# Rebalancing the two MoE routing groups from 10/6 to 9/7 batches, with earlier first routing and delayed second-group scatters

A Trainium2 kernel in raw Bass, reviewed for correctness before it was run.

## The reference

~~~python
import numpy as np
import jax
import jax.numpy as jnp
def _softmax(x, axis=-1):
    return jax.nn.softmax(x, axis=axis)
def _gelu(x):
    return jax.nn.gelu(x, approximate=True)
def _silu(x):
    return jax.nn.silu(x)
def _sigmoid(x):
    return jax.nn.sigmoid(x)
def _layernorm(x, axis=-1, eps=1e-05):
    m = jnp.mean(x, axis=axis, keepdims=True)
    v = jnp.var(x, axis=axis, keepdims=True)
    return (x - m) / jnp.sqrt(v + eps)
def _scatter_add(tgt, idx, src, axis=0):
    return tgt.at[idx].add(src)
def _segment_sum(src, seg, n):
    return jax.ops.segment_sum(src, seg, n)
kernel_name = 'mk_hybrid_d1_jaxref_r8_07c625'
def setup_inputs(seed: int=0):
    np.random.seed(seed)
    _w = jnp.asarray
    def _L0_attn_a_setup():
        import jax, jax.numpy as jnp
        import numpy as np
        B, M, D = (8, 256, 128)
        def _rope_tables(m, d):
            i = jnp.arange(d // 2, dtype=jnp.float32)
            theta = jnp.power(jnp.float32(10000.0), -2.0 * (i - 1.0) / d)
            ang = jnp.arange(m, dtype=jnp.float32)[:, None] * theta[None, :]
            return (jnp.cos(ang), jnp.sin(ang))
        def _rotate(t, cos, sin):
            te, to = (t[..., 0::2], t[..., 1::2])
            re = te * cos + to * sin
            ro = -te * sin + to * cos
            return jnp.stack([re, ro], axis=-1).reshape(t.shape)
        key = jax.random.key(seed)
        kx, kq, kk, kv = jax.random.split(key, 4)
        x = jax.random.normal(kx, (B, M, D), dtype=jnp.float32)
        wq = jax.random.normal(kq, (D, D), dtype=jnp.float32) * 0.02
        wk = jax.random.normal(kk, (D, D), dtype=jnp.float32) * 0.02
        wv = jax.random.normal(kv, (D, D), dtype=jnp.float32) * 0.02
        return {'x': x, 'wq': wq, 'wk': wk, 'wv': wv}
    _L0_attn_a_in = _L0_attn_a_setup()
    def _L0_attn_b_setup():
        import jax, jax.numpy as jnp
        import numpy as np
        import math
        B, T, C = (2, 256, 128)
        H, DK, DV = (16, 64, 64)
        key = jax.random.key(seed)
        ks = jax.random.split(key, 5)
        x = jax.random.normal(ks[0], (B, T, C), dtype=jnp.float32)
        w_q = jax.random.normal(ks[1], (H, DK, C), dtype=jnp.float32) / math.sqrt(C)
        w_k = jax.random.normal(ks[2], (H, DK, C), dtype=jnp.float32) / math.sqrt(C)
        w_v = jax.random.normal(ks[3], (H, DV, C), dtype=jnp.float32) / math.sqrt(C)
        w_o = jax.random.normal(ks[4], (H * DV, C), dtype=jnp.float32) / math.sqrt(C)
        return {'x': x, 'w_q': w_q, 'w_k': w_k, 'w_v': w_v, 'w_o': w_o}
    _L0_attn_b_in = _L0_attn_b_setup()
    def _L0_ffn_setup():
        import jax, jax.numpy as jnp
        import numpy as np
        B, S, D, F, E = (4, 256, 128, 512, 8)
        key = jax.random.key(seed)
        ks = jax.random.split(key, 7)
        s1 = 1.0 / np.sqrt(D)
        s2 = 1.0 / np.sqrt(F)
        x = jax.random.normal(ks[0], (B, S, D), dtype=jnp.float32)
        W1 = jax.random.uniform(ks[1], (E, D, F), jnp.float32, -s1, s1)
        b1 = jax.random.uniform(ks[2], (E, F), jnp.float32, -s1, s1)
        W2 = jax.random.uniform(ks[3], (E, F, D), jnp.float32, -s2, s2)
        b2 = jax.random.uniform(ks[4], (E, D), jnp.float32, -s2, s2)
        Wr = jax.random.uniform(ks[5], (D, E), jnp.float32, -s1, s1)
        br = jax.random.uniform(ks[6], (E,), jnp.float32, -s1, s1)
        return {'x': x, 'W1': W1, 'b1': b1, 'W2': W2, 'b2': b2, 'Wr': Wr, 'br': br}
    _L0_ffn_in = _L0_ffn_setup()
    _d = {'L0_attn_a_x': _L0_attn_a_in['x'], 'L0_attn_a_wq': _L0_attn_a_in['wq'], 'L0_attn_a_wk': _L0_attn_a_in['wk'], 'L0_attn_a_wv': _L0_attn_a_in['wv'], 'L0_attn_b_w_q': _L0_attn_b_in['w_q'], 'L0_attn_b_w_k': _L0_attn_b_in['w_k'], 'L0_attn_b_w_v': _L0_attn_b_in['w_v'], 'L0_attn_b_w_o': _L0_attn_b_in['w_o'], 'L0_ffn_W1': _L0_ffn_in['W1'], 'L0_ffn_b1': _L0_ffn_in['b1'], 'L0_ffn_W2': _L0_ffn_in['W2'], 'L0_ffn_b2': _L0_ffn_in['b2'], 'L0_ffn_Wr': _L0_ffn_in['Wr'], 'L0_ffn_br': _L0_ffn_in['br']}
    _x0 = _d['L0_attn_a_x']
    _d['L0_attn_a_x'] = jax.random.normal(jax.random.fold_in(jax.random.key(seed), 1), (16, 256, 128), dtype=_x0.dtype)
    del _x0
    return _d
def reference(L0_attn_a_x, L0_attn_a_wq, L0_attn_a_wk, L0_attn_a_wv, L0_attn_b_w_q, L0_attn_b_w_k, L0_attn_b_w_v, L0_attn_b_w_o, L0_ffn_W1, L0_ffn_b1, L0_ffn_W2, L0_ffn_b2, L0_ffn_Wr, L0_ffn_br):
    def _L0_attn_a_ref(x, wq, wk, wv):
        import jax, jax.numpy as jnp
        import numpy as np
        B, M, D = (8, 256, 128)
        def _rope_tables(m, d):
            i = jnp.arange(d // 2, dtype=jnp.float32)
            theta = jnp.power(jnp.float32(10000.0), -2.0 * (i - 1.0) / d)
            ang = jnp.arange(m, dtype=jnp.float32)[:, None] * theta[None, :]
            return (jnp.cos(ang), jnp.sin(ang))
        def _rotate(t, cos, sin):
            te, to = (t[..., 0::2], t[..., 1::2])
            re = te * cos + to * sin
            ro = -te * sin + to * cos
            return jnp.stack([re, ro], axis=-1).reshape(t.shape)
        b, m, d = x.shape
        q = x @ wq.T
        k = x @ wk.T
        v = x @ wv.T
        cos, sin = _rope_tables(m, d)
        qr = _rotate(q, cos, sin)
        kr = _rotate(k, cos, sin)
        scale = 1.0 / jnp.sqrt(jnp.float32(d))
        scores = jnp.einsum('bqd,bkd->bqk', qr, kr) * scale
        attn = jax.nn.softmax(scores, axis=-1)
        return jnp.einsum('bqk,bkd->bqd', attn, v)
    def _L0_attn_b_ref(x, w_q, w_k, w_v, w_o):
        import jax, jax.numpy as jnp
        import numpy as np
        import math
        B, T, C = (2, 256, 128)
        H, DK, DV = (16, 64, 64)
        dk = w_q.shape[1]
        q = jnp.einsum('ntc,hdc->nhtd', x, w_q)
        k = jnp.einsum('ntc,hdc->nhtd', x, w_k)
        v = jnp.einsum('ntc,hdc->nhtd', x, w_v)
        a = jnp.einsum('nhtd,nhsd->nhts', q, k) / jnp.sqrt(jnp.asarray(dk, x.dtype))
        t = a.shape[-1]
        mask = jnp.arange(t)[:, None] < jnp.arange(t)[None, :]
        a = jnp.where(mask[None, None], jnp.asarray(-jnp.inf, a.dtype), a)
        a = jax.nn.softmax(a, axis=-1)
        y = jnp.einsum('nhts,nhsd->nthd', a, v)
        y = y.reshape(y.shape[0], y.shape[1], -1)
        return y @ w_o
    def _L0_ffn_ref(x, W1, b1, W2, b2, Wr, br):
        import jax, jax.numpy as jnp
        import numpy as np
        B, S, D, F, E = (4, 256, 128, 512, 8)
        b, s, d = x.shape
        e = Wr.shape[1]
        logits = x @ Wr + br
        idx = jnp.argmax(logits, axis=-1)
        probs = jax.nn.softmax(logits, axis=-1)
        gates = jnp.take_along_axis(probs, idx[..., None], axis=-1)[..., 0]
        xf = x.reshape(-1, d)
        idxf = idx.reshape(-1)
        gf = gates.reshape(-1)
        out = jnp.zeros_like(xf)
        for ei in range(e):
            h = jax.nn.gelu(xf @ W1[ei] + b1[ei], approximate=False)
            y = h @ W2[ei] + b2[ei]
            mask = (idxf == ei).astype(xf.dtype)
            out = out + y * (gf * mask)[:, None]
        return out.reshape(b, s, d)
    x = L0_attn_a_x
    x = x + _L0_attn_a_ref(_layernorm(x, axis=-1), L0_attn_a_wq, L0_attn_a_wk, L0_attn_a_wv)
    x = x + _L0_ffn_ref(_layernorm(x, axis=-1), L0_ffn_W1, L0_ffn_b1, L0_ffn_W2, L0_ffn_b2, L0_ffn_Wr, L0_ffn_br)
    x = x + _L0_attn_b_ref(_layernorm(x, axis=-1), L0_attn_b_w_q, L0_attn_b_w_k, L0_attn_b_w_v, L0_attn_b_w_o)
    x = x + _L0_ffn_ref(_layernorm(x, axis=-1), L0_ffn_W1, L0_ffn_b1, L0_ffn_W2, L0_ffn_b2, L0_ffn_Wr, L0_ffn_br)
    return x
_drawn_inputs = setup_inputs
def setup_inputs(seed=0):
    import zlib
    import numpy as np
    out = dict(_drawn_inputs(seed))
    spreads = {}
    factors = {'L0_attn_a_wq': 8.0, 'L0_attn_a_wk': 8.0, 'L0_ffn_b1': 5.938, 'L0_ffn_b2': 4.257}
    for name, (base, spread) in spreads.items():
        noise = np.random.default_rng([zlib.crc32(name.encode()), seed]).standard_normal(out[name].shape)
        drawn = base * np.exp(spread * noise) if base else spread * noise
        out[name] = jnp.asarray(drawn.astype(out[name].dtype))
    for name, factor in factors.items():
        out[name] = (out[name] * factor).astype(out[name].dtype)
    return out
~~~

## The kernel before

This version passed the check below.

Parts that the change does not touch are left out, as marked.

~~~python
from contextlib import ExitStack
import numpy as np
import concourse.bass as bass
from concourse import mybir
F32 = mybir.dt.float32
F32R = mybir.dt.float32r
BF16 = mybir.dt.bfloat16
I32 = mybir.dt.int32
ALU = mybir.AluOpType
ACT = mybir.ActivationFunctionType
AX = mybir.AxisListType
P = 128
NB, M, D = 16, 256, 128
TPB = M // P
NT = NB * TPB
H, DK = 16, 64
NPAIR = H // 2
E, F = 8, 512
FC = F // P
GROUPS = 2
GBS = (10, 6)
GB0 = (0, GBS[0])
GTS = tuple(n * TPB for n in GBS)
GT0 = (0, GTS[0])
NJS = tuple(n + E - 1 for n in GTS)
NJ0 = (0, NJS[0])
GT, NJ = max(GTS), max(NJS)
NL = sum(NJS)
DI = D + 1
NONE = GT * P
W1W = F + FC
W2W = FC * D + D
RING = 4
EPS = 1e-5
SCALE_A = float(1.0 / np.sqrt(np.float32(D)))
SCALE_B = float(1.0 / np.sqrt(np.float32(DK)))
MASKED, HIGHEST = -3.0e38, 3.4e38
LENT = NL - 3 - NJS[0]
XCHUNKS = ((0, 4), (4, None))
C_ID, C_UP, C_ONE = 0, P, 2 * P
C_ZERO, C_MASK = 3 * P, 4 * P
C_E8 = 5 * P
C_SCAN = C_E8 + E
C_TILE = C_SCAN + E * sum(GTS)
C_W = C_TILE + NJ * E
def one_pass(ap):
    return ap.bitcast(F32R)
def ds(i, n=1):
    return bass.ds(i, n)
def fixed(v):
    return isinstance(v, int)
def wait(eng, sem, value):
    if not fixed(value) or value > 0:
        eng.wait_ge(sem, value)
def turns(eng, body, first, last, n=2):
    assert first % n == 0 and last % n == 0
    with eng.Fori(first // n, last // n) as turn:
        for u in range(n):
            body(turn * n + u, u)
def peeled(body, first, last, n=2):
    for s in range(first, last):
        body(s, s % n)
VW = M
S_BANKS = ((0, 1), (2, 0), (1, 2), (0, 1), (2, 0), (1, 2), (0, 1), (0, 2))
T_BANKS, QK_BANK, OUT_BANK, AV_BANK = (3, 4), 5, 6, 7
def expert_steps(eng, step, first=0, beside=None):
    second, tail = NJS[0] // RING * RING, NL // RING * RING
    peeled(step, first, 2 * RING, RING)
    turns(eng, step, 2 * RING, second, RING)
    peeled(step, second, second + RING, RING)
    turns(eng, step, second + RING, tail, RING)
    for s in range(tail, NL + 5):
        step(s, s % RING)
        if beside is not None and NL <= s < NL + 4:
            beside(s - NL)
def batches(k):
    return NB * (k // GROUPS) + GB0[k % GROUPS] + GBS[k % GROUPS]
def has(b, n=NB):
    return not fixed(b) or 0 <= b < n
def build(nc, ids, x, wqk_a, wv_a, rope, w_q, w_k, wv_b, w_o, W1, b1t, W2, b2, Wr, br, cst, out):
    ctx = ExitStack()
    with ctx:
        def sb(name, shape, dt=F32):
            return ctx.enter_context(nc.sbuf_tensor(name, shape, dt))
        def sem(name):
            return ctx.enter_context(nc.semaphore(name))
        xs_dram = [nc.dram_tensor(f"xs_dram{k}", [P * NJS[k % GROUPS], DI], F32, kind="Internal").ap() for k in range(4)]
        yt_dram = [nc.dram_tensor(f"yt_dram{k}", [NONE + P * NJ, D], F32, kind="Internal").ap() for k in range(4)]
        X = sb("X", [P, NT, D])
        CST = sb("CST", [P, C_W])
        ident = CST[:, C_ID:C_ID + P]
        upperb = sb("upperb", [P, P], BF16)
        onesb = sb("onesb", [P, P], BF16)
        half = sb("half", [P, TPB])
        WQK = sb("WQK", [P, 4, D])
        WVA = sb("WVA", [P, D])
        ROPE = sb("ROPE", [P, 2, 2 * M])
        WQKh, WQKl = (sb(n, [P, 2, H * DK]) for n in ("WQKh", "WQKl"))
        WVBh, WVBl = (sb(n, [P, H * DK]) for n in ("WVBh", "WVBl"))
        WO = sb("WO", [P, NPAIR, D])
        W1S = sb("W1S", [P, E, W1W])
        W2S = sb("W2S", [P, E, W2W])
        WRS = sb("WRS", [P, E])
        BRS = sb("BRS", [P, E])
        LN = {}
        for n in "AFB":
            LN[n] = {
                "stats": sb(f"stats{n}", [P, 2, TPB, 6]), "mv": sb(f"mv{n}", [P, 2, TPB, 2]),
                "var": sb(f"var{n}", [P, 2, TPB]), "rstd": sb(f"rstd{n}", [P, 2, TPB]),
                "out": LN["A"]["out"] if n == "B" else sb(f"ln{n}", [P, 2, TPB, D]),
                "s_stats": sem(f"ln{n}_stats"), "s_mv": sem(f"ln{n}_mv"), "s_var": sem(f"ln{n}_var"),
                "s_rstd": sem(f"ln{n}_rstd"), "s_out": sem(f"ln{n}_out"),
            }
        TOK = sb("TOK", [P, NT, DI])
        XY = sb("XY", [P, NL, DI])
        lent = XY[:, NJS[0]:NL, :].rearrange("p j d -> p (j d)")
        xs1 = sb("xs1", [P, 2, D])
        w1b1 = sb("w1b1", [P, 2, W1W])
# ... lines 119 to 132 left out
        WQKB = yT[:, 0].rearrange("p a m -> p (a m)").rearrange("p (a c) -> p a c", a=2)
        WVB = pb.rearrange("p a b -> p (a b)")[:, 0:H * DK]
# ... lines 135 to 138 left out
        LG = sb("LG", [P, NT, E])
        GATE = sb("GATE", [P, NT])
        IDS = sb("IDS", [P, NT + NJ], I32)
        POS = sb("POS", [P, NT], I32)
        TE = sb("TE", [P, NL], I32)
# ... lines 144 to 165 left out
        PS = ctx.enter_context(nc.psum_tensor("PS", [P, 8, 512], F32))
# ... lines 167 to 181 left out
        returned, lent_returned = [sem(f"returned{k}") for k in range(4)], sem("lent_returned")
        f_in, f_xT_ps, f_xT, f_w, f_h_ps, f_gelu, f_y_ps, f_y = (
            sem("f_" + n) for n in ("in", "xT_ps", "xT", "w", "h_ps", "gelu", "y_ps", "y"))
        b_wh, b_wl = (sem(n) for n in ("b_wh", "b_wl"))
# ... lines 186 to 193 left out
        def _(sp):
# ... lines 195 to 218 left out
            for k in range(4):
                g = k % GROUPS
                xsv = xs_dram[k].rearrange("(p j) d -> p j d", p=P)
                sp.wait_ge(scattered[k], 16 * GTS[g])
                for c, (j0, j1) in enumerate(XCHUNKS):
                    j1 = NJS[g] if j1 is None else j1
                    sp.dma_start(XY[:, NJ0[g] + j0:NJ0[g] + j1, :], xsv[:, j0:j1, :]).then_inc(xs_in[k][c], 16)
                if k % 2 == 1:
                    for kk in (k - 1, k):
                        sp.wait_ge(returned[kk], 16 * (NJS[kk % GROUPS] - (LENT if kk == 1 else 0)))
                        if kk == 1:
                            sp.wait_ge(lent_returned, 16 * LENT)
                        t0, gt = GT0[kk % GROUPS], GTS[kk % GROUPS]
                        ytv = yt_dram[kk][0:gt * P, :].rearrange("(t p) d -> p t d", p=P)
                        for q in range(gt // 4) if kk == 3 else (0,):
                            a, b = (4 * q, 4 * q + 4) if kk == 3 else (0, gt)
                            sp.dma_start(TOK[:, t0 + a:t0 + b, 0:D], ytv[:, a:b, :]).then_inc(
                                last_gathered[q] if kk == 3 else gathered[kk], 16)
            ov = out.rearrange("b (t p) d -> p (b t) d", p=P)
            for q in range(8):
# ... lines 239 to 242 left out
        def _(pool):
            nc.gpsimd.memset(XY[:, 0:NJ, 0:D], 0.0).then_inc(s_zero, 1)
            pool.wait_ge(s_ids, 16)
            nc.gpsimd.tensor_copy(XY[:, 0:NJ, D].bitcast(I32), IDS[:, NT:NT + NJ]).then_inc(s_zero, 1)
            nc.gpsimd.tensor_copy(TOK[:, :, D].bitcast(I32), IDS[:, 0:NT]).then_inc(s_zero, 1)
            pool.wait_ge(s_castb, 1)
            def rstd(ln, n, slot):
                pool.wait_ge(ln["s_var"], n + 1)
                nc.gpsimd.tensor_tensor(ln["rstd"][:, slot, :], ln["var"][:, slot, :], half[:, :],
                                        ALU.pow).then_inc(ln["s_rstd"], 1)
# ... lines 253 to 256 left out
                    in_=TOK[:, tile, :], in_offset=None).then_inc(scattered[k], 16)
            def before_scatters(k):
                pool.wait_ge(r_step, STEPS * (k + 1))
                pool.wait_ge(r_tok, batches(k))
                pool.wait_ge(s_xs0, 64)
            def give_back(k):
                for j in range(NJS[k % GROUPS]):
                    if k == 1 and j == LENT:
                        attn_b(0, 0)
                    tile = NJ0[k % GROUPS] + j
                    pool.wait_ge(f_y, NL * (k // GROUPS) + tile + 1)
                    nc.gpsimd.indirect_dma_start(
                        out=yt_dram[k],
                        out_offset=bass.IndirectOffsetOnAxis(ap=XY[:, tile, D:DI].bitcast(I32), axis=0),
                        in_=XY[:, tile, 0:D], in_offset=None).then_inc(
                            lent_returned if k == 1 and j < LENT else returned[k], 16)
            def attn_a(s, u):
                if has(s):
                    rstd(LN["A"], s, u)
                if has(s - 4):
                    rstd(LN["F"], s - 4, u)
                b = s - 1
                if has(b):
                    pool.wait_ge(a_qks, b + 1)
                    wait(pool, a_rope, b)
                    if fixed(b) and b == 0:
                        pool.wait_ge(s_wa, 48)
                    nc.gpsimd.tensor_tensor(rot[:, 1, :], qks[:, :], ROPE[:, 1, :], ALU.mult).then_inc(a_sin, 1)
            peeled(attn_a, 0, 8)
            turns(pool, attn_a, 8, 14)
            for s in range(14, NB + 5):
                attn_a(s, s % 2)
                if s == 16:
                    before_scatters(0)
                for t in range(4 * (s - 16), min(4 * (s - 15), GTS[0])) if s >= 16 else ():
                    scatter(0, t)
            before_scatters(1)
            for t in range(GTS[1]):
                scatter(1, t)
            def attn_b(s, u, more=None):
                hb, fb = s - 1, s - 2
                for p in range(NPAIR):
                    b, pair = (hb, p - 1) if p >= 1 else (fb, NPAIR - 1)
                    if p == 3 and has(s):
                        rstd(LN["B"], s, u)
                    if p == 5 and has(fb):
                        rstd(LN["F"], fb + NB, u)
                    for i in range(2):
                        hh = 2 * pair + i
                        if has(b):
                            pool.wait_ge(b_rinv, b * H + (hh + 1))
                            pool.sem_inc(pool_waited)
                            nc.gpsimd.tensor_scalar(pb[:, hh % 4, 0:P], pb[:, hh % 4, 0:P], rib[:, hh % 4, 0:1], 1.0,
                                                    ALU.mult, ALU.mult)
                            nc.gpsimd.tensor_scalar(pb[:, hh % 4, P:3 * P], pb[:, hh % 4, P:3 * P],
                                                    rib[:, hh % 4, 1:2], 1.0, ALU.mult, ALU.mult).then_inc(b_p, 1)
                        if more is not None:
                            more(2 * p + i)
            def scatter2(h):
                if h == 0:
                    before_scatters(2)
                for t in range(GTS[0] * h // H, GTS[0] * (h + 1) // H):
                    scatter(2, t)
            give_back(0)
            give_back(1)
            peeled(attn_b, 1, 4)
            turns(pool, attn_b, 4, 12)
            attn_b(12, 0)
            attn_b(13, 1, scatter2)
            turns(pool, attn_b, 14, 16)
            peeled(attn_b, 16, 18)
            before_scatters(3)
            for t in range(GTS[1]):
                scatter(3, t)
            give_back(2)
            give_back(3)
        @block.scalar
        def _(act):
            def router_copies(n, tile, slot, bank):
                act.wait_ge(LN["F"]["s_out"], n + 1)
                nc.scalar.copy(TOK[:, ds(tile, TPB), 0:D], LN["F"]["out"][:, slot, :, :]).then_inc(r_tok, 1)
                act.wait_ge(r_xT_ps, n + 1)
                wait(act, r_lg_ps, n - 1)
                nc.scalar.copy(fT[:, slot, :], PS[:, bank, 0:M]).then_inc(r_xT, 1)
            def attn_a(s, u):
                v = (u + 1) % 2
                b = s - 1
                if has(b):
                    act.wait_ge(a_xT_ps, b + 1)
                    wait(act, a_v_ps, b - 1)
                    nc.scalar.copy(xnT[:, v, :], PS[:, 4, 0:M]).then_inc(a_xT, 1)
                b = s - 5
                if has(b):
                    router_copies(b, TPB * b, v, 7)
                b = s - 3
                if has(b):
                    act.wait_ge(a_pT_ps, b + 1)
                    wait(act, a_out_ps, b - 1)
                    nc.scalar.copy(pTa[:, v, :, :], PS[:, 3, :].rearrange("p (t m) -> p t m", t=TPB)).then_inc(a_pT, 1)
                b = s - 1
                if has(b):
                    act.wait_ge(a_qk_ps, b + 1)
                    wait(act, a_sin, b)
                    nc.scalar.copy(qks[:, :], PS[:, 1, :]).then_inc(a_qks, 1)
                b = s - 2
# ... lines 362 to 375 left out
            def route(k):
                act.wait_ge(r_step, STEPS * k + SHIFT_STEP)
                nc.scalar.activation(r_ex[:, 0:GTS[k % GROUPS], :], r_sh[:, 0:GTS[k % GROUPS], :], ACT.Exp).then_inc(r_exp, 1)
            def experts(layer):
                n0 = NL * layer
                def ring(j):
                    return n0 if fixed(j) and j < 2 else n0 + (j - 1)
                def step(s, u):
                    w, v = u % 2, (u + 1) % 2
                    j = s - 2
                    if has(j, NL):
                        act.wait_ge(f_xT_ps, n0 + (j + 1))
                        wait(act, f_h_ps, ring(j))
                        nc.scalar.copy(xsT[:, w, :], PS[:, 2 + w, 0:P]).then_inc(f_xT, 1)
                    j = s - 3
                    if has(j, NL):
                        act.wait_ge(f_h_ps, n0 + (j + 1))
                        wait(act, f_y_ps, ring(j))
# ... lines 394 to 397 left out
                route(GROUPS * layer + 1)
                expert_steps(act, step, 0, first_quarter if layer == 0 else None)
            def first_quarter(i):
                attn_b(0, 0, 2 * i, 2 * i + 2)
            def weight_parts(q):
                if q == 0:
                    act.wait_ge(s_wb, 64)
                c = slice(q % 2 * 512, q % 2 * 512 + 512)
                nc.scalar.copy(one_pass(WQKh[:, q // 2, c]), WQKB[:, q // 2, c]).then_inc(b_wh, 1)
            def attn_b(s, u, p0=0, p1=NPAIR):
                hb, fb, v = s - 1, s - 2, (u + 1) % 2
                for p in range(p0, p1):
                    b, pair = (hb, p - 4) if p >= 4 else (fb, p + 4)
                    if has(b):
                        act.wait_ge(b_av, b * NPAIR + (pair + 1))
                        if pair == 0:
                            wait(act, b_out_ps, b - 1)
                        nc.scalar.copy(yT[:, v if b is hb else u, pair, :], PS[:, AV_BANK, 0:M]).then_inc(b_y, 1)
                    if has(hb):
                        n = hb * NPAIR + p
                        act.wait_ge(b_qk_ps, n + 1)
                        wait(act, b_s_ps, n - 1)
                        nc.scalar.copy(qk[:, p % 2, :, :].rearrange("p a m -> p (a m)"), PS[:, QK_BANK, :]).then_inc(b_qk, 1)
                        act.wait_ge(b_v_ps, n + 1)
                        if p == 0:
                            wait(act, b_av, (hb - 1) * NPAIR)
                        nc.scalar.copy(vb[:, v, p % 2, p // 2 * VW:(p // 2 + 1) * VW],
                                       PS[:, AV_BANK, M:2 * M]).then_inc(b_v, 1)
                    b, pair = (hb, p - 1) if p >= 1 else (fb, NPAIR - 1)
                    for i in range(2):
                        hh = 2 * pair + i
                        if has(b):
                            cnt = b * H + hh
                            act.wait_ge(b_nb, cnt + 1)
                            wait(act, b_pT_ps, cnt - 3)
                            wait(act, b_rinv, cnt - 3)
                            r, bank = hh % 4, S_BANKS[pair][i]
                            nc.scalar.activation(pb[:, r, 0:P], PS[:, bank, 0:P], ACT.Exp, bias=nbb[:, r, 0:1],
                                                 scale=-1.0, accum_out=rsb[:, r, 0:1])
                            nc.scalar.activation(pb[:, r, P:3 * P], PS[:, bank, P:3 * P], ACT.Exp,
                                                 bias=nbb[:, r, 1:2], scale=-1.0,
                                                 accum_out=rsb[:, r, 1:2]).then_inc(b_exp, 1)
                    if p == 6 and has(fb):
                        router_copies(fb + NB, TPB * fb, u, OUT_BANK)
                    if p == 6 and has(s):
                        act.wait_ge(b_xT_ps, s + 1)
                        nc.scalar.copy(one_pass(xh[:, u, :]), PS[:, OUT_BANK, M:2 * M]).then_inc(b_xT, 1)
            peeled(attn_a, 0, 8)
            turns(act, attn_a, 8, 16)
            route(0)
            for s in range(16, NB + 5):
                attn_a(s, s % 2)
                if s >= NB + 1:
                    weight_parts(s - (NB + 1))
            nc.scalar.copy(one_pass(WVBh[:, :]), WVB).then_inc(b_wh, 1)
            experts(0)
            peeled(attn_b, 1, 4)
            turns(act, attn_b, 4, 12)
            route(2)
            turns(act, attn_b, 12, 16)
            peeled(attn_b, 16, 18)
            experts(1)
        @block.vector
        def _(dve):
            dve.wait_ge(s_cst, 16)
            nc.vector.tensor_copy(upperb[:, :], CST[:, C_UP:C_UP + P])
            nc.vector.tensor_copy(onesb[:, :], CST[:, C_ONE:C_ONE + P])
            nc.vector.memset(half[:, :], -0.5).then_inc(s_castb, 1)
            def bn_stats(ln, n, tile, slot):
                dve.sem_inc(dve_waited)
                for i in range(TPB):
                    last = nc.vector.bn_stats(ln["stats"][:, slot, i, :], X[:, ds(tile + i), :])
                last.then_inc(ln["s_stats"], 1)
            def bn_aggr(ln, n, slot):
                dve.wait_ge(ln["s_stats"], n + 1)
                dve.sem_inc(dve_waited)
                for i in range(TPB):
                    last = nc.vector.bn_aggr(ln["mv"][:, slot, i, :], ln["stats"][:, slot, i, :])
                last.then_inc(ln["s_mv"], 1)
            def norm_var(ln, n, slot):
                dve.wait_ge(ln["s_mv"], n + 1)
                nc.vector.tensor_scalar(ln["var"][:, slot, :], ln["mv"][:, slot, :, 1], EPS, None,
                                        ALU.add).then_inc(ln["s_var"], 1)
# ... lines 481 to 491 left out
            def logits(n, tile, bank):
                dve.wait_ge(r_lg_ps, n + 1)
                nc.vector.tensor_tensor(LG[:, ds(tile, TPB), :],
                                        PS[:, bank, M:M + TPB * E].rearrange("p (t e) -> p t e", t=TPB),
                                        BRS[:, None, :].to_broadcast([P, TPB, E]), ALU.add).then_inc(r_lg, 1)
            def attn_a(s, u):
                v = (u + 1) % 2
                if fixed(s) and s == 0:
# ... lines 500 to 555 left out
            def route(k, between=None):
                g = k % GROUPS
                t0, gt, nj = GT0[g], GTS[g], NJS[g]
                lg = LG[:, t0:t0 + gt, :]
                scan0 = C_SCAN + E * GT0[g]
# ... lines 561 to 568 left out
                def then(ins):
                    done[0] += 1
                    ins.then_inc(r_step, 1)
                    if between is not None and done[0] % PACE == 0:
                        n = done[0] % STEPS // PACE
                        between((n if n else PACED) - 1)
                    dve.wait_ge(r_step, done[0])
                def over_e(ap):
# ... lines 577 to 622 left out
                then(nc.vector.reduce_sum(te, cmp, AX.X))
                then(nc.vector.tensor_scalar(TE[:, NJ0[g]:NJ0[g] + nj], te, float(E - 1), None, ALU.min))
                assert done[0] == STEPS * (k + 1), done[0]
            def experts(layer):
                n0 = NL * layer
                def ring(j):
                    return n0 if fixed(j) and j < 2 else n0 + (j - 1)
                def step(s, u):
                    v, w, r = (u + 1) % 2, u % 2, u % RING
                    if has(s - 2, NL):
                        e = dve.value_load(TE[0:1, ds(s - 2)], min_val=0, max_val=E - 1)
                    j = s - 5
                    if has(j, NL):
                        n = n0 + j
                        dve.wait_ge(f_y_ps, n + 1)
                        nc.vector.tensor_tensor(XY[:, ds(j), 0:D], PS[:, 6 + v, 0:D],
                                                w2b2[:, (u - 5) % RING, FC * D:W2W], ALU.add).then_inc(f_y, 1)
                    j = s - 2
                    if has(j, NL):
                        n = n0 + j
                        if fixed(j) and j == 0 and layer == 0:
# ... lines 644 to 647 left out
                        nc.vector.tensor_copy(w1b1[:, w, :], W1S[:, ds(e), :])
                        wait(dve, f_y, n0 if fixed(j) and j < RING else n0 + (j - (RING - 1)))
                        nc.vector.tensor_copy(w2b2[:, (u - 2) % RING, :], W2S[:, ds(e), :]).then_inc(f_w, 1)
                    j = s
                    if has(j, NL):
                        for kk in range(GROUPS):
                            for c, (j0, _) in enumerate(XCHUNKS):
                                if fixed(j) and j == (NJ0[kk] if kk else j0):
                                    dve.wait_ge(xs_in[GROUPS * layer + kk][c], 16)
                        wait(dve, f_xT_ps, ring(j))
                        nc.vector.tensor_copy(xs1[:, w, :], XY[:, ds(j), 0:D]).then_inc(f_in, 1)
                route(GROUPS * layer + 1, lambda i: step(i, i % RING))
                expert_steps(dve, step, PACED, first_quarter if layer == 0 else None)
            def first_quarter(i):
                attn_b(0, 0, 2 * i, 2 * i + 2)
            def weight_parts(q):
                c = slice(q % 2 * 512, q % 2 * 512 + 512)
# ... lines 665 to 667 left out
            def combine(tile, s_inc):
# ... lines 669 to 672 left out
                if s_inc is not None:
                    last.then_inc(s_inc, 1)
            def attn_b(s, u, p0=0, p1=NPAIR):
                hb, fb, v = s - 1, s - 2, (u + 1) % 2
                def reciprocal(b, hh):
# ... lines 678 to 681 left out
                for p in range(p0, p1):
                    if p == 7 and has(s):
                        dve.wait_ge(b_xT, s + 1)
                        nc.vector.tensor_tensor(one_pass(xl[:, u, :]), PS[:, OUT_BANK, M:2 * M], xh[:, u, :],
                                                ALU.subtract).then_inc(b_xl, 1)
                    b, pair = (hb, p - 1) if p >= 1 else (fb, NPAIR - 1)
                    if has(b):
                        dve.wait_ge(b_s_ps, b * NPAIR + (pair + 1))
                        for i in range(2):
                            dve.sem_inc(dve_waited)
                            hh = 2 * pair + i
                            for c0, c1, m in ((0, P, C_MASK), (P, 3 * P, C_ZERO)):
                                ps = PS[:, S_BANKS[pair][i], c0:c1]
                                last = nc.vector.tensor_tensor_reduce(
                                    ps, ps, CST[:, m:m + c1 - c0], -SCALE_B, HIGHEST, ALU.add, ALU.min,
                                    nbb[:, hh % 4, c0 // P:c0 // P + 1])
                            last.then_inc(b_nb, 1)
# ... lines 699 to 704 left out
                        wait(dve, b_xT_ps, s - 1)
                        bn_stats(LN["B"], s, TPB * s, u)
                        bn_aggr(LN["B"], s, u)
                        norm_var(LN["B"], s, u)
                    if p == 4 and has(s):
                        norm_apply(LN["B"], s, TPB * s, u)
                    if p == 4 and has(fb):
                        dve.wait_ge(b_out_ps, fb + 1)
                        nc.vector.tensor_tensor(X[:, ds(TPB * fb, TPB), :],
                                                PS[:, OUT_BANK, 0:TPB * D].rearrange("p (t d) -> p t d", t=TPB),
                                                X[:, ds(TPB * fb, TPB), :], ALU.add).then_inc(b_x, 1)
                        dve.wait_ge(b_x, fb + 1)
                        dve.wait_ge(r_tok, fb + (NB - 1))
                        bn_stats(LN["F"], fb + NB, TPB * fb, u)
                        bn_aggr(LN["F"], fb + NB, u)
                        norm_var(LN["F"], fb + NB, u)
                    if p == 5 and has(fb):
                        norm_apply(LN["F"], fb + NB, TPB * fb, u)
                    if has(b):
                        reciprocal(b, 2 * pair)
                    tb, tpair = (hb, p - 2) if p >= 2 else (fb, p - 2 + NPAIR)
                    for i in range(2):
                        if has(tb):
                            hh = 2 * tpair + i
                            dve.wait_ge(b_pT_ps, tb * H + (hh + 1))
                            wait(dve, b_av, tb * NPAIR + (tpair - 1))
                            nc.vector.tensor_copy(pT[:, hh % 4, :], PS[:, T_BANKS[i], 0:3 * P]).then_inc(b_pT, 1)
                    if has(b):
                        reciprocal(b, 2 * pair + 1)
                    if p == 7 and has(fb):
                        logits(fb + NB, TPB * fb, OUT_BANK)
            peeled(attn_a, 0, 8)
            turns(dve, attn_a, 8, 16)
            route(0)
            for s in range(16, NB + 5):
                attn_a(s, s % 2)
                if s >= NB + 1:
                    weight_parts(s - (NB + 1))
            experts(0)
            dve.wait_ge(b_wh, 5)
            nc.vector.tensor_tensor(one_pass(WVBl[:, :]), WVB, WVBh[:, :], ALU.subtract).then_inc(b_wl, 1)
            peeled(attn_b, 1, 4)
            turns(dve, attn_b, 4, 10)
            peeled(attn_b, 10, 12)
            route(2)
            turns(dve, attn_b, 12, 16)
            peeled(attn_b, 16, 18)
            experts(1)
            dve.wait_ge(gathered[2], 16)
            for q in range(8):
                if 4 * q >= GT0[1]:
                    dve.wait_ge(last_gathered[q - GT0[1] // 4], 16)
                for b in range(2):
                    combine(4 * q + TPB * b, x_done if b == 1 else None)
        @block.tensor
        def _(pe):
            mm, tr = nc.tensor.matmul, nc.tensor.transpose
            def split(ps, lhs, rhs):
                mm(ps, one_pass(lhs[0]), one_pass(rhs[0]), start=True, stop=False)
                mm(ps, one_pass(lhs[0]), one_pass(rhs[1]), start=False, stop=False)
                return mm(ps, one_pass(lhs[1]), one_pass(rhs[0]), start=False, stop=True)
            def router_T(n, slot, bank):
                pe.wait_ge(LN["F"]["s_out"], n + 1)
                for i in range(TPB):
                    last = tr(PS[:, bank, i * P:(i + 1) * P], LN["F"]["out"][:, slot, i, :], ident)
                last.then_inc(r_xT_ps, 1)
            def router(n, slot, bank):
# ... lines 772 to 775 left out
                last.then_inc(r_lg_ps, 1)
            def attn_a(s, u):
                v = (u + 1) % 2
                b = s - 1
# ... lines 780 to 840 left out
            def route(k):
                bank = ROUTE_BANKS[k]
                pe.wait_ge(r_step, STEPS * k + HOT_STEP)
                if k == 2:
                    pe.wait_ge(r_lg, batches(k))
                n = E * GTS[k % GROUPS]
                hot = r_hot[:, 0:n]
                mm(PS[:, bank, 0:n], upperb[:, :], hot, start=True, stop=True)
# ... lines 849 to 851 left out
            def experts(layer):
                n0 = NL * layer
                def ring(j):
                    return n0 if fixed(j) and j < 2 else n0 + (j - 1)
                def step(s, u):
                    v, w, r = (u + 1) % 2, u % 2, u % RING
                    j = s - 1
                    if has(j, NL):
                        n = n0 + j
                        pe.wait_ge(f_in, n + 1)
                        wait(pe, f_xT, ring(j))
                        tr(PS[:, 2 + v, 0:P], xs1[:, v, :], ident).then_inc(f_xT_ps, 1)
                    j = s - 3
                    if has(j, NL):
                        n = n0 + j
                        pe.wait_ge(f_xT, n + 1)
# ... lines 868 to 873 left out
                    j = s - 4
                    if has(j, NL):
                        n = n0 + j
                        pe.wait_ge(f_gelu, n + 1)
                        wait(pe, f_y, ring(j))
                        for c in range(FC):
                            last = mm(PS[:, 6 + w, 0:D], hT[:, w, c, :], w2b2[:, r, c * D:(c + 1) * D],
                                      start=c == 0, stop=c == FC - 1)
                        last.then_inc(f_y_ps, 1)
                route(GROUPS * layer + 1)
                expert_steps(pe, step, 0, first_quarter if layer == 0 else None)
            def first_quarter(i):
                attn_b(0, 0, 2 * i, 2 * i + 2)
            def attn_b(s, u, p0=0, p1=NPAIR):
                hb, fb, v = s - 1, s - 2, (u + 1) % 2
                def scores(b, pair):
# ... lines 890 to 915 left out
                for p in range(p0, p1):
                    b, pair = (hb, p - 1) if p >= 1 else (fb, NPAIR - 1)
                    if has(b):
                        scores(b, pair)
# ... lines 920 to 942 left out
                                          start=k == 0 and i == 0, stop=k == NPAIR - 1, skip_group_check=True)
                        if p == 3:
                            last.then_inc(b_out_ps, 1)
                    if p == 6 and has(s):
                        if has(fb):
                            pe.wait_ge(b_x, fb + 1)
                        if fixed(s) and s == 0:
                            pe.wait_ge(f_y, NL - 1)
                        pe.wait_ge(LN["B"]["s_out"], s + 1)
                        for i in range(TPB):
                            last = tr(PS[:, OUT_BANK, M + i * P:M + (i + 1) * P], LN["B"]["out"][:, u, i, :], ident)
                        last.then_inc(b_xT_ps, 1)
                    if p == 6 and has(fb):
                        router_T(fb + NB, u, OUT_BANK)
                    if p == 7 and has(fb):
                        if has(s):
                            pe.wait_ge(b_xT, s + 1)
                            pe.wait_ge(b_xl, s + 1)
                        router(fb + NB, u, OUT_BANK)
                    b, pair = (hb, p - 2) if p >= 2 else (fb, p - 2 + NPAIR)
                    if has(b):
                        transposes(b, pair)
                    b, pair = (hb, p - 3) if p >= 3 else (fb, p - 3 + NPAIR)
                    if has(b):
                        if has(hb):
                            pe.wait_ge(b_v, n + 1)
                        else:
                            wait(pe, b_y, b * NPAIR + pair)
                        product(b, pair, v if b is hb else u)
            pe.wait_ge(s_cst, 16)
            pe.wait_ge(s_castb, 1)
            peeled(attn_a, 0, 8)
            turns(pe, attn_a, 8, 16)
            route(0)
            for s in range(16, NB + 5):
                attn_a(s, s % 2)
            experts(0)
            pe.wait_ge(f_y, NL)
            pe.wait_ge(b_wl, 5)
            peeled(attn_b, 1, 4)
            turns(pe, attn_b, 4, 12)
            route(2)
            turns(pe, attn_b, 12, 16)
            peeled(attn_b, 16, 18)
            experts(1)
STEPS, SHIFT_STEP, HOT_STEP, READ_STEP = 28, 2, 6, 9
ROUTE_BANKS = (7, 5, 6, 5)
PACE = 4
PACED = STEPS // PACE
_OUT = (NB, M, D)
def tables():
    i = np.arange(D // 2, dtype=np.float32)
    theta = np.power(np.float32(10000.0), (np.float32(-2.0) * (i - np.float32(1.0)) / np.float32(D)).astype(np.float32))
    ang = (np.arange(M, dtype=np.float32)[:, None] * theta[None, :].astype(np.float32)).astype(np.float32)
    cos, sin = np.cos(ang).T, np.sin(ang).T
    rope = np.zeros((P, 2, 2, M), np.float32)
    rope[0::2, 0], rope[1::2, 0] = cos[:, None, :], cos[:, None, :]
    rope[0::2, 1], rope[1::2, 1] = sin[:, None, :], -sin[:, None, :]
    cst = np.zeros((P, C_W), np.float32)
    r = np.arange(P)
    cst[:, C_ID:C_ID + P] = np.eye(P)
    cst[:, C_UP:C_UP + P] = r[:, None] < r[None, :]
    cst[:, C_ONE:C_ONE + P] = 1.0
    cst[:, C_ZERO:C_ZERO + P] = 0.0
    cst[:, C_MASK:C_MASK + P] = np.where(r[:, None] < r[None, :], MASKED, 0.0)
    cst[:, C_E8:C_E8 + E] = E - np.arange(E)
    for t0, gt in zip(GT0, GTS):
        cst[:, C_SCAN + E * t0:C_SCAN + E * (t0 + gt)] = (np.arange(E * gt) % gt != 0)
    cst[:, C_TILE:C_TILE + NJ * E] = np.arange(NJ * E) // E
    return rope.reshape(P, 2, 2 * M), cst
def kernel(**inputs):
# ... lines 1014 to 1018 left out
    rope, cst = tables()
    local = np.concatenate([np.arange(gt) for gt in GTS])
    ids = np.concatenate([local[None, :] * P + np.arange(P)[:, None],
                          NONE + np.arange(P * NJ).reshape(P, NJ)], axis=1).astype(np.int32)
# ... lines 1023 to 1042 left out
    args = [nc.dram_tensor(n, v.shape, mybir.dt.from_np(v.dtype), kind="ExternalInput").ap()
            for n, v in arrays.items()]
    out = nc.dram_tensor("out_dram", _OUT, F32, kind="ExternalOutput").ap()
# ... lines 1046 to 1049 left out
~~~

## The change

The change splits the sixteen batches 9/7 instead of 10/6. The first group's routing can then run as soon as attention step 13 has produced its ninth batch of logits, and its scatters spread over the remaining attention steps, three tiles per step. The second group's scatters are held until eight expert tiles are finished (`WARM`), so they stay out of the way while the expert pipeline fills. The third routing's scatters move to attention-B step 15.

~~~diff
--- before.py
+++ after.py
@@ -17,9 +17,9 @@
 NPAIR = H // 2
 E, F = 8, 512
 FC = F // P
 GROUPS = 2
-GBS = (10, 6)
+GBS = (9, 7)
 GB0 = (0, GBS[0])
 GTS = tuple(n * TPB for n in GBS)
 GT0 = (0, GTS[0])
 NJS = tuple(n + E - 1 for n in GTS)
@@ -60,8 +60,9 @@
 def peeled(body, first, last, n=2):
     for s in range(first, last):
         body(s, s % n)
 VW = M
+WARM = 8
 S_BANKS = ((0, 1), (2, 0), (1, 2), (0, 1), (2, 0), (1, 2), (0, 1), (0, 2))
 T_BANKS, QK_BANK, OUT_BANK, AV_BANK = (3, 4), 5, 6, 7
 def expert_steps(eng, step, first=0, beside=None):
     second, tail = NJS[0] // RING * RING, NL // RING * RING
@@ -285,13 +286,14 @@
             peeled(attn_a, 0, 8)
             turns(pool, attn_a, 8, 14)
             for s in range(14, NB + 5):
                 attn_a(s, s % 2)
-                if s == 16:
+                if s == 14:
                     before_scatters(0)
-                for t in range(4 * (s - 16), min(4 * (s - 15), GTS[0])) if s >= 16 else ():
+                for t in range(3 * (s - 14), min(3 * (s - 13), GTS[0])):
                     scatter(0, t)
             before_scatters(1)
+            pool.wait_ge(f_y, WARM)
             for t in range(GTS[1]):
                 scatter(1, t)
             def attn_b(s, u, more=None):
                 hb, fb = s - 1, s - 2
@@ -319,14 +321,14 @@
                     scatter(2, t)
             give_back(0)
             give_back(1)
             peeled(attn_b, 1, 4)
-            turns(pool, attn_b, 4, 12)
-            attn_b(12, 0)
-            attn_b(13, 1, scatter2)
-            turns(pool, attn_b, 14, 16)
+            turns(pool, attn_b, 4, 14)
+            attn_b(14, 0)
+            attn_b(15, 1, scatter2)
             peeled(attn_b, 16, 18)
             before_scatters(3)
+            pool.wait_ge(f_y, NL + WARM)
             for t in range(GTS[1]):
                 scatter(3, t)
             give_back(2)
             give_back(3)
@@ -442,10 +444,11 @@
                     if p == 6 and has(s):
                         act.wait_ge(b_xT_ps, s + 1)
                         nc.scalar.copy(one_pass(xh[:, u, :]), PS[:, OUT_BANK, M:2 * M]).then_inc(b_xT, 1)
             peeled(attn_a, 0, 8)
-            turns(act, attn_a, 8, 16)
+            turns(act, attn_a, 8, 14)
             route(0)
+            turns(act, attn_a, 14, 16)
             for s in range(16, NB + 5):
                 attn_a(s, s % 2)
                 if s >= NB + 1:
                     weight_parts(s - (NB + 1))
@@ -733,10 +736,11 @@
                         reciprocal(b, 2 * pair + 1)
                     if p == 7 and has(fb):
                         logits(fb + NB, TPB * fb, OUT_BANK)
             peeled(attn_a, 0, 8)
-            turns(dve, attn_a, 8, 16)
+            turns(dve, attn_a, 8, 14)
             route(0)
+            turns(dve, attn_a, 14, 16)
             for s in range(16, NB + 5):
                 attn_a(s, s % 2)
                 if s >= NB + 1:
                     weight_parts(s - (NB + 1))
@@ -971,10 +975,11 @@
                         product(b, pair, v if b is hb else u)
             pe.wait_ge(s_cst, 16)
             pe.wait_ge(s_castb, 1)
             peeled(attn_a, 0, 8)
-            turns(pe, attn_a, 8, 16)
+            turns(pe, attn_a, 8, 14)
             route(0)
+            turns(pe, attn_a, 14, 16)
             for s in range(16, NB + 5):
                 attn_a(s, s % 2)
             experts(0)
             pe.wait_ge(f_y, NL)
~~~

## The check

The check is the build for the chip, then a run in the instruction-level simulator with its race detector on. The run must end, and the outputs must be finite and agree with the reference within bounds. The ways it can end:

A. it passes
B. a data race: two accesses to the same memory (SBUF, PSUM or DRAM) that nothing orders, a PSUM bank conflict among them
C. a semaphore race: a wait that different increments can meet, or an increment or clear that is not ordered with a wait and can change what the wait sees
D. deadlock or hang: instructions wait on each other for ever, whether the build finds the cycle, the simulator stops, or the run times out
E. NaN or inf turns up in an output or on the way
F. wrong values: finite, but they differ from the reference by more than the check allows
G. a read of memory that was never written or still holds another tile's data, or an access out of bounds
H. the build refuses the kernel: no space, an operand or instruction that the hardware rules do not allow, or a check of the builder such as low-precision accumulation
I. the chip stops the program with an error

## The review, before the run

New constants: `GTS=(18,14)`, `GT0=(0,18)`, `NJS=(25,21)`, `NJ0=(0,25)`, `NL=46` as before, `LENT=18`, `NONE=18*128`. Code that assumed multiples of four tiles, or a group boundary at batch 10, is the main risk.

**Checked and found safe**
- Route 0 inputs: the last stage of `attn_a` is `s - 5`, because the loops end at `NB+4`. After step 13, batches 0..8 are complete, exactly the nine that `batches(0)` asks for.
- Pool at s=14: `before_scatters(0)` follows `attn_a(14)`. DVE reaches its step 14 after `route(0)`, which does not need that Pool step, so there is no cycle.
- Scatter count: `range(3*(s-14), min(3*(s-13), 18))` over s=14..19 gives 18, matching `16 * GTS[g]`. Group 1 scatters 14.
- `pool.wait_ge(f_y, WARM)`: f_y reaches 8 at DVE step 12 from group-0 tiles alone. Group 1 is first needed at j=25. The same holds for `NL + WARM`.
- `xs_in` for group 1: j=25 lies in `peeled(step, 24, 28)`, so it is fixed and the wait is emitted.
- Lent region: it starts at tile 25 and the zeroed part ends at `NJ=25`. It is larger than before. The returned counts are 18 lent + 3 = 21.
- Padding: 18+7 and 14+7 tiles cover any routing. Dummy ids stay below `NONE + P*NJ`.
- Route 2 after DVE step 11 has 26 batches and needs 25. `scatter2` at step 15 covers 18 tiles.
- Every `turns` bound is even.

**Doubtful: the group-1 gather before attention B**
SP writes TOK tiles 18..31 and signals `gathered[1]`. DVE's `combine` must not read tile 18 before that signal. Tile 18 belongs to batch 9.

DVE still runs `turns(dve, attn_b, 4, 10)` then `peeled(attn_b, 10, 12)`, while the other engines use plain turns there. That peel fits a wait emitted only for a fixed s at the old boundary, 10. The wait itself is in lines not shown. Batch 9 now falls inside the loop, where s is a register expression. A condition such as `fixed(s) and s == GB0[1]` never fires, and a hard-coded 10 comes one batch late. Nothing else visible orders that DMA with DVE. The Trainium skill's "DMA: Bandwidth & Descriptors" page says the full completion semaphore is what establishes that data has landed.

**Least trusted: the final gather and combine**
SP uses `for q in range(gt // 4) if kk == 3`. With gt=14 this gives three DMAs, covering tiles 18..29. Tiles 30 and 31 are never loaded. The old 12 divided evenly.

DVE uses `if 4 * q >= GT0[1]` and `last_gathered[q - GT0[1] // 4]`:
- q=4: 16 >= 18 is false, so there is no wait, yet `combine(18, ...)` reads group-1 tiles 18 and 19. The preceding `gathered[2]` wait covers only group 0. This read is unordered with the q=0 DMA into tiles 18..21.
- q=5 and q=6 wait on entries 1 and 2, whose DMAs cover tiles 22..25 and 26..29. q=5 also reads tiles 20 and 21, which belong to entry 0.
- q=7 waits on `last_gathered[3]`, which no DMA increments.

This section is therefore broken for certain; only the first symptom is open. If the hidden list has three entries, index 3 stops construction. If it has four or more, the build passes. The unordered TOK access at batch 9, or at the latest at q=4, then comes before the endless wait at q=7. With the race detector on, the race should be reported first.

**Other**
PE's reuse of bank 7 after `route(0)` depends on a `READ_STEP` wait that is not shown. Route 0 already sat between attention steps before, so this probably carries over. The numerics are unchanged.

Chances: A 2%, B 42%, C 1%, D 17%, E 1%, F 3%, G 3%, H 30%, I 1%.

Forecast: B

## The result

The version failed with a data race.

~~~text
RaceCondition: Single-core race (core 0)
READ(TOK) without proper synchronization with prior op WRITE(TOK) that updates gathered1 to 16, but this READ only waited on gathered1 >= 0. The prior op is SDMA packets on HWDGE queue of SP (qSPDynamicHW) engines 0,1,2,3,4,5,6,7,8,9,10,11,12,13,14,15 (#28 on engine 0).
Prior Instruction I-87 :  SP DMACopy wait:S[lent_returned]>=288 out=[dt.float32@TOK_set+2322:[[4128, 128], [129, 14], [1, 128]]] in=[dt.float32@yt_dram1_set:[[128, 128], [16384, 14], [1, 128]]] queue=qSPDynamicHW mode=Copy oob_is_err=True cce_op=AluOpType.bypass single_packet=False ant_dge_precooked=True  update:S[gathered1]+=16
Current Instruction I-6277 : DVE TensorScalarPtr out=[dt.float32@X_set:R[DVE_tmp_6275][[4096, 128], [1, 128]]] in=[dt.float32@TOK_set:R[DVE_tmp_6282][[4128, 128], [1, 128]], dt.float32@GATE_set:R[DVE_tmp_6286][[32, 128], [1, 1]], dt.float32@X_set:R[DVE_tmp_6275][[4096, 128], [1, 128]]] op0=AluOpType.mult reverse0=False op1=AluOpType.add reverse1=False apply_transpose=False is_tensor_scalar_addr=False is_scalar_tensor_tensor=True is_tensor_tensor_scan=False negate_second_output=False 
~~~

## The repair

A later version passed the same check. Against the failing version:

~~~diff
--- before.py
+++ after.py
@@ -20,18 +20,19 @@
 GROUPS = 2
 GBS = (9, 7)
 GB0 = (0, GBS[0])
 GTS = tuple(n * TPB for n in GBS)
 GT0 = (0, GTS[0])
 NJS = tuple(n + E - 1 for n in GTS)
 NJ0 = (0, NJS[0])
 GT, NJ = max(GTS), max(NJS)
 NL = sum(NJS)
+LASTQ = GT0[1] // 4
 DI = D + 1
 NONE = GT * P
 W1W = F + FC
 W2W = FC * D + D
 RING = 4
 EPS = 1e-5
 SCALE_A = float(1.0 / np.sqrt(np.float32(D)))
 SCALE_B = float(1.0 / np.sqrt(np.float32(DK)))
 MASKED, HIGHEST = -3.0e38, 3.4e38
@@ -225,20 +226,21 @@
                     j1 = NJS[g] if j1 is None else j1
                     sp.dma_start(XY[:, NJ0[g] + j0:NJ0[g] + j1, :], xsv[:, j0:j1, :]).then_inc(xs_in[k][c], 16)
                 if k % 2 == 1:
                     for kk in (k - 1, k):
                         sp.wait_ge(returned[kk], 16 * (NJS[kk % GROUPS] - (LENT if kk == 1 else 0)))
                         if kk == 1:
                             sp.wait_ge(lent_returned, 16 * LENT)
                         t0, gt = GT0[kk % GROUPS], GTS[kk % GROUPS]
                         ytv = yt_dram[kk][0:gt * P, :].rearrange("(t p) d -> p t d", p=P)
-                        for q in range(gt // 4) if kk == 3 else (0,):
-                            a, b = (4 * q, 4 * q + 4) if kk == 3 else (0, gt)
+                        for q in range(8 - LASTQ) if kk == 3 else (0,):
+                            q4 = 4 * (LASTQ + q) - t0
+                            a, b = (max(q4, 0), q4 + 4) if kk == 3 else (0, gt)
                             sp.dma_start(TOK[:, t0 + a:t0 + b, 0:D], ytv[:, a:b, :]).then_inc(
                                 last_gathered[q] if kk == 3 else gathered[kk], 16)
             ov = out.rearrange("b (t p) d -> p (b t) d", p=P)
             for q in range(8):
                 sp.wait_ge(x_done, q + 1)
                 sp.dma_start(ov[:, 4 * q:4 * q + 4, :], X[:, 4 * q:4 * q + 4, :]).then_inc(s_out, 16)
             sp.wait_ge(s_out, 8 * 16)
         @block.gpsimd
         def _(pool):
@@ -742,28 +744,28 @@
             turns(dve, attn_a, 14, 16)
             for s in range(16, NB + 5):
                 attn_a(s, s % 2)
                 if s >= NB + 1:
                     weight_parts(s - (NB + 1))
             experts(0)
             dve.wait_ge(b_wh, 5)
             nc.vector.tensor_tensor(one_pass(WVBl[:, :]), WVB, WVBh[:, :], ALU.subtract).then_inc(b_wl, 1)
             peeled(attn_b, 1, 4)
-            turns(dve, attn_b, 4, 10)
-            peeled(attn_b, 10, 12)
+            turns(dve, attn_b, 4, 8)
+            peeled(attn_b, 8, 12)
             route(2)
             turns(dve, attn_b, 12, 16)
             peeled(attn_b, 16, 18)
             experts(1)
             dve.wait_ge(gathered[2], 16)
             for q in range(8):
-                if 4 * q >= GT0[1]:
-                    dve.wait_ge(last_gathered[q - GT0[1] // 4], 16)
+                if q >= LASTQ:
+                    dve.wait_ge(last_gathered[q - LASTQ], 16)
                 for b in range(2):
                     combine(4 * q + TPB * b, x_done if b == 1 else None)
         @block.tensor
         def _(pe):
             mm, tr = nc.tensor.matmul, nc.tensor.transpose
             def split(ps, lhs, rhs):
                 mm(ps, one_pass(lhs[0]), one_pass(rhs[0]), start=True, stop=False)
                 mm(ps, one_pass(lhs[0]), one_pass(rhs[1]), start=False, stop=False)
                 return mm(ps, one_pass(lhs[1]), one_pass(rhs[0]), start=False, stop=True)
~~~

## Which parts matter

Each of these was run through the same check:

- only the part of the repair at lines 29 to 29 (from `DI = D + 1`) of the failing version: failed with a data race, as before
- only the part of the repair at lines 751 to 752 (from `turns(dve, attn_b, 4, 10)`) of the failing version: failed with a data race ("RaceCondition: Single-core race (core 0) / WRITE(TOK) without proper synchronization with prior op READ(TOK) which is DVE instruction #2699, but this WRITE is only synchronized with DVE instructions through #2680. The current op is SDMA packets on HWDGE queue of SP (qSPDynamicHW) engines 0,1,2,3,4,5,6,7,8,9,10,11,12,13,14,15 (#34 on engine 0). / Prior Instruction I-9177 : DVE TensorScalarPtr out=[dt.float32@X_set+2304:[[4096, 128], [1, 128]]] in=[dt.float32@TOK_set+2322:[[4128, 128], [1, 128]], dt.float32@GATE_set+18:[[32, 128], [1, 1]], dt.float32@X_set")
- the repair without its part at lines 234 to 235 (from `for q in range(gt // 4) if kk == 3 else (0,):`) of the failing version: deadlocked ("DeadlockException: Deadlock detected! / simulate(): machine quiescent with 9 timeline(s) still parked — deadlock: /   core 0 I-115: parked on SemWait { wait: SyncWait { sync_type: semaphore, id: 209, ant_name: Some("x_done"), wait_mode: sem_ge_imm, wait_value: Some(8), wait_reg: None }, receive_overhead_ns: 0 }")
- the repair without its part at lines 751 to 752 (from `turns(dve, attn_b, 4, 10)`) of the failing version: failed with a data race, as before
- the repair without its part at lines 759 to 760 (from `if 4 * q >= GT0[1]:`) of the failing version: failed with a data race ("RaceCondition: Single-core race (core 0) / WRITE(TOK) without proper synchronization with prior op READ(TOK) which is DVE instruction #2699, but this WRITE is only synchronized with DVE instructions through #2680. The current op is SDMA packets on HWDGE queue of SP (qSPDynamicHW) engines 0,1,2,3,4,5,6,7,8,9,10,11,12,13,14,15 (#34 on engine 0). / Prior Instruction I-9178 : DVE TensorScalarPtr out=[dt.float32@X_set+2304:[[4096, 128], [1, 128]]] in=[dt.float32@TOK_set+2322:[[4128, 128], [1, 128]], dt.float32@GATE_set+18:[[32, 128], [1, 1]], dt.float32@X_set")

## Why

**The fault.** Moving `GBS` from (10, 6) to (9, 7) moves the second group's first tile, `GT0[1]`, from 20 to 18 and its first batch from 10 to 9. DVE's attention-B loops were left as `turns(dve, attn_b, 4, 10)` followed by `peeled(attn_b, 10, 12)`. Step 10 used to be the first batch of group 1 and ran with an integer `s`. Step 9 is now inside `turns`, at turn 4 with u = 1, where `s` is a register expression.

**The message.** The write starts at `TOK_set+2322`, which is 18 × 129, and covers 14 tiles, 18 to 31. Its wait of 288 is 16 × `LENT` with `LENT` = 46 − 3 − 25 = 18. It is therefore SP's gather for kk = 1, which increments `gathered[1]`. The reader is a DVE `TensorScalarPtr` whose TOK, GATE and X addresses are all in registers. That is the shape of a `combine` inside `turns`. It had waited only on `gathered1 >= 0`, meaning not at all.

The line that waits on `gathered[1]` is left out above, but the runs show how it behaves. The repair's peel changes only steps 8 and 9 from register to integer. With the peel alone the report moves to a different place, and with everything except the peel it stays as before. So the runs fit a wait that is emitted only for an integer `s`, at the group's first batch. A hard-coded 10 does not fit, since peeling steps 8 and 9 would then add no wait before the step 9 read, and the first race would have stayed.

**Second fault, hidden behind the first.** The final gather and combine assume that the group boundary falls on a multiple of four.
- DVE's `if 4 * q >= GT0[1]` tests 16 >= 18 at q = 4, so nothing is waited for, yet `combine(18, ...)` reads group 1. The peel-only run reports this read: `X_set+2304` is 18 × 128 and `GATE_set+18` names tile 18. The writer is #34. Counting SP's DMAs in code order from #28, one each, there are two XY loads for k = 2, two for k = 3, `gathered[2]`, then the first kk = 3 gather, which is #34.
- SP's `range(gt // 4)` is 14 // 4 = 3, so tiles 30 and 31 are never gathered and only entries 0 to 2 of `last_gathered` are incremented. DVE at q = 7 waits on entry 3.

The deadlock run keeps SP's old loop. In code order SP issues its three gathers and then reaches the output loop, where it parks on `x_done` >= 8. DVE has raised `x_done` to 7 and must pass its q = 7 wait before the eighth increment. SP waits for DVE, and DVE waits for an increment that no instruction left in the program makes. DVE's side is read from the code; the message as printed shows only the park on `x_done`, which by the code is SP's.

**The repair.** Three edits are each needed.
- `peeled(attn_b, 8, 12)` makes step 9 an integer, so the existing wait is emitted. This removes the reported race.
- `if q >= LASTQ`, with `LASTQ` = 4, adds the missing wait at q = 4. Indices for q = 5 to 7 are unchanged, because `GT0[1] // 4` is also 4.
- SP's new bounds give tiles 18–19, 20–23, 24–27 and 28–31. These are the parts that DVE's q = 4 to 7 read, with four increments.

These are cures: each read now follows the completion of the DMA that fills it. The `LASTQ` definition alone changes nothing.

**Not involved.** The earlier `route(0)`, the three-per-step scatters, `WARM` and the move of `scatter2` are all kept in the passing version.

**Not settled.** The exact text of the hidden wait is not shown. The failing version's own behaviour past its first report was not run.

## On a chip

The fault would do harm on a chip: DVE may add whatever TOK held before the gather landed, and the "DMA: Bandwidth & Descriptors" skill page names the completion semaphore as the ordering that a kernel author has. Whether the timing would lose the first race is not shown. By the code, the wait on `last_gathered[3]` would hang the chip whatever the timing, because no DMA increments it.

## The review in hindsight

The forecast was right, and the cause was named. The deciding step was noticing that DVE alone ran `peeled(attn_b, 10, 12)` where the other engines used plain turns. From that the review inferred a wait emitted only for a fixed `s` at the old boundary: "Batch 9 now falls inside the loop, where s is a register expression." It offered two forms for the hidden wait, and the runs fit the `GB0[1]` form, not a hard-coded 10.

The final section was also worked out correctly with numbers. The missing wait at q = 4 shows in a partial run, and the three DMAs and the never-incremented entry 3 account for the deadlock in another. The doubt about a three-entry list stopping construction did not come true, since the build went through; that list's length is in lines left out above.

"Least trusted" went to the final gather, which the printed code showed to be broken, while the batch 9 wait sat in lines not shown. Both were real faults, and the batch 9 read, which comes earlier in code order, was the one reported.

## What to carry to other kernels

When a group size or boundary constant changes, list every loop split that was placed for the old value. A wait emitted only for an integer step disappears once its step falls inside a register loop. Check every division of the new count and boundary as well: 14 // 4 dropped two tiles and one increment, and 4 * q >= 18 skipped a wait that 4 * q >= 20 had not needed. Go on after the first fault, since here curing the race alone exposed a second race, and a partial cure of that exposed a deadlock.
